# A change to a kernel

A Trainium2 kernel in raw Bass. Each change is traced through the code before it is run; then its result is given, and at the end why.

## The inputs

The reference program's inputs, by name, type and shape:

~~~text
x: float32 [64, 64, 512]
cond_1024: float32 [64, 256]
L0_cond_W3: float32 [256, 512]
L0_cond_b3: float32 [512]
L0_cond_W2: float32 [512, 512]
L0_cond_b2: float32 [512]
L0_ffn_w_up_q: int32 [2048, 512]
L0_ffn_w_up_scale: float32 [2048, 8]
L0_ffn_b_up: float32 [2048]
L0_ffn_w_up_lora_a: float32 [512, 16]
L0_ffn_w_up_lora_b: float32 [16, 2048]
L0_ffn_w_down_q: int32 [512, 2048]
L0_ffn_w_down_scale: float32 [512, 32]
L0_ffn_b_down: float32 [512]
L0_ffn_w_down_lora_a: float32 [2048, 16]
L0_ffn_w_down_lora_b: float32 [16, 512]
~~~

## The kernel

This version passes the check below. Parts that the changes do not touch are left out, as marked.

~~~python
from contextlib import ExitStack
import concourse.bass as bass
from concourse import mybir
P = 128
QUAD = 32
T = 512
ALU = mybir.AluOpType
ACT = mybir.ActivationFunctionType
AXIS_X = mybir.AxisListType.X
F32 = mybir.dt.float32
F32R = mybir.dt.float32r
I32 = mybir.dt.int32
M4, M5, M2, M3, M1, M7, M6 = range(7)
W_PLACE = {M2: 0, M5: 1, M1: 2, M6: 3, M7: 4, M3: 5, M4: 6}
A21, A11, A22, A12 = range(4)
X_PLACE = {M3: 0, M4: 1, M6: 2, M7: 3, M1: 4, M5: 5, M2: 6}
BA, BB, BP, BQ = range(4)
def adaln_ffn(nc, x, small, w2, codes, scales, tables, out):
    SBS, _, KD, _ = x.shape
    D, BATCH = KD * P, SBS * 2 * T // 64
    COLUMNS = 16 + 3 * KD + 4
    KC = (small.shape[1] - COLUMNS) // (BATCH + D)
    NP, NH, SEQ = 8, 16, 64
    PER = T // SEQ
    UNITS = 16
    ZERO_POINT = 7.5
    RING6 = 6
    FIRST = [("U", 0), ("U", 1), ("D", 0, 0), ("D", 0, 1), ("U", 2), ("U", 3), ("D", 1, 0), ("D", 1, 1),
             ("U", 4), ("U", 5), ("D", 2, 0), ("D", 2, 1), ("U", 6), ("U", 7), ("D", 3, 0), ("D", 3, 1)]
    MIDDLE = [("U", 0), ("U", 1), ("U", 2), ("D", 0, 0), ("D", 0, 1), ("U", 3), ("U", 4), ("D", 1, 0), ("D", 1, 1),
              ("U", 5), ("U", 6), ("D", 2, 0), ("D", 2, 1), ("U", 7), ("W", 0), ("W", 1), ("D", 3, 0), ("D", 3, 1)]
    LAST = [("U", 0), ("U", 1), ("U", 2), ("D", 0, 0), ("D", 0, 1), ("U", 3), ("U", 4), ("D", 1, 0), ("D", 1, 1),
            ("U", 5), ("U", 6), ("U", 7), ("D", 2, 0), ("D", 2, 1), ("D", 3, 0), ("D", 3, 1)]
    ON_DVE, ON_ACT, SUMMED = (0, 2, 3, 5, 6), (1, 4, 7), (0, 1, 2, 3, 4, 5, 7, 6)
    def sum_no(s, t):
        return SUMMED.index(t) + 1 if s == 0 else 8 * s + t + 1
    def gate_no(s, t):
        return ON_ACT.index(t) + 1 if s == 0 else len(ON_ACT) + 8 * (s - 1) + t + 1
    def slots(s):
        return MIDDLE if s < SBS - 1 else LAST
    def uid(unit):
        return unit[1] if unit[0] == "U" else NP + 2 * unit[1] + unit[2]
    def chain_no(s, unit):
        return UNITS * (s - 1) + [v for v in slots(s) if v[0] != "W"].index(unit)
    MODULATED = [3, 4, 6, 7, 8, 10, 11, 12]
    def x2_set(s, p):
        return p % 2 + (2 if s == SBS - 1 and p >= NP - 2 else 0)
    def up_no(s, p):
        return NP * (s - 1) + p
    def down_no(s, ph, dd):
        return NP * s + 2 * ph + dd
    FIRST_TILE = {("W", 0, 0): 0, ("W", 0, 1): 4}
    for n, unit in enumerate(FIRST):
        FIRST_TILE[unit] = 8 + 4 * n + (8 if n >= 14 else 0)
    FIRST_TILE[("W", 1, 0)], FIRST_TILE[("W", 1, 1)] = 64, 68
    with ExitStack() as ctx:
# ... lines 57 to 64 left out
        ctx.enter_context(nc.sbuf_tensor("arena", [P, (at - nc.sbuf_base + 3) // 4 + 2], F32))
        def sb(name, shape, dt, over, skip=0):
            return nc.alloc_sbuf_tensor_at(name, shape, dt, offset=place[over] + skip)
# ... lines 68 to 79 left out
        res = sb("res", [P, KD, 2, T], F32, "res")
# ... lines 81 to 83 left out
        s4 = sb("s4", [P, T], F32, "s4")
# ... lines 85 to 105 left out
        whole = [sb(f"whole{v}", [P, 1024], F32, "x2", 32768 + 4096 * v) for v in range(2)] + [sb("whole2", [P, 1024], F32, "codes2")]
        scale = [sb(f"scale{v}", [P, 1024], F32, "x2", 40960 + 4096 * v) for v in range(2)] + [sb("scale2", [P, 1024], F32, "s4")]
        plain = [sb("plain0", [P, 4, 2, 2 * P], F32R, "x2", 49152), sb("plain1", [P, 4, 2, 2 * P], F32R, "ring", 14336 + 4096)]
        full = f[0]
        wide = sb("wide", [P, NH, P], F32R, "f", 8192)
        raw_tables = sb("raw_tables", [P, 2 * D + NH * P], F32, "res")
        THREE = 3 * QUAD
        lora_flat, raw_lora = lora[0:THREE].rearrange("p v d -> p (v d)"), raw_tables[0:THREE, 0:2 * D]
        wide_flat, raw_wide = wide[0:THREE].rearrange("p h c -> p (h c)"), raw_tables[0:THREE, 2 * D:2 * D + NH * P]
        raw_w2 = sb("raw_w2", [P, KD, D], F32, "x2")
        warm = sb("warm", [P, P + T], F32R, "f")
        raw_cond = small_in[:, COLUMNS:COLUMNS + KC * BATCH].rearrange("p (k b) -> p k b", k=KC)
        raw_w3 = small_in[:, COLUMNS + KC * BATCH:].rearrange("p (m k c) -> p m k c", m=KD, k=KC)
        first_columns = COLUMNS + KC * BATCH + KC * P
        made_w = nc.dram_tensor("made_w", [UNITS, P, 7, 4 * P], F32, kind="Internal").ap()
        COPIES = 8
        made_s = nc.dram_tensor("made_s", [UNITS, 2, COPIES, 1024], F32, kind="Internal").ap()
        made_w2 = nc.dram_tensor("made_w2", [KD, P, 2 * D], F32, kind="Internal").ap()
        ps = [ctx.enter_context(nc.psum_tensor(f"ps{b}", [P, T], F32)) for b in range(8)]
        def sem(name):
            return ctx.enter_context(nc.semaphore(name))
        small_loaded, tables_loaded = sem("small_loaded"), sem("tables_loaded")
        rest_loaded, zeroed, warmed = sem("rest_loaded"), sem("zeroed"), sem("warmed")
        x_loaded = [sem(f"x_loaded{t}") for t in range(8)]
        w2_raw = [sem(f"w2_raw{k}") for k in range(KD)]
        code_loaded = [sem(f"code_loaded{v}") for v in range(3)]
        scales_copied, first_scales_copied, w3_loaded = sem("scales_copied"), sem("first_scales_copied"), sem("w3_loaded")
        scale_loaded = [sem(f"scale_loaded{v}") for v in range(3)]
        res_loaded, out_stored = sem("res_loaded"), sem("out_stored")
        w_loaded = [[sem(f"w_loaded{v}_{o}") for o in range(7)] for v in range(2)]
        w2_loaded = [sem(f"w2_loaded{k}") for k in range(KD)]
        w2_stored = sem("w2_stored")
        plain_stored = [sem(f"plain_stored{v}") for v in range(2)]
        made_stored = [sem(f"made_stored{v}") for v in range(2)]
        gate_ready, gate_done, bias_done = sem("gate_ready"), sem("gate_done"), sem("bias_done")
        w2_cast, w2_split, tab_cast, tab_split = sem("w2_cast"), sem("w2_split"), sem("tab_cast"), sem("tab_split")
        x_summed, x_gated, x_shifted = sem("x_summed"), sem("x_gated"), sem("x_shifted")
        x_mod_dve, x_mod_act, x_hi_done, x_split = sem("x_mod_dve"), sem("x_mod_act"), sem("x_hi_done"), sem("x_split")
        w_step, z_ready, z_done = sem("w_step"), sem("z_ready"), sem("z_done")
        x1_summed, x1_hi_done, x1_split = sem("x1_summed"), sem("x1_hi_done"), sem("x1_split")
        x1p_hi_done, x1p_split = sem("x1p_hi_done"), sem("x1p_split")
        dequantized, lora_ready, whole_done = sem("dequantized"), sem("lora_ready"), sem("whole_done")
        plain_hi, plain_split = sem("plain_hi"), sem("plain_split")
        made_summed, made_hi, made_split = sem("made_summed"), sem("made_hi"), sem("made_split")
        tile_done, full_done, x2p_hi_done, x2p_split = (
            sem("tile_done"), sem("full_done"), sem("x2p_hi_done"), sem("x2p_split"))
        prod = [sem(f"prod{o}") for o in range(7)]
        s4_done, e_done, c21_done, t_done = sem("s4_done"), sem("e_done"), sem("c21_done"), sem("t_done")
        relu_done, q_up_done, q_down_done = sem("relu_done"), sem("q_up_done"), sem("q_down_done")
        res_done, res_fixed, res_summed = sem("res_done"), sem("res_fixed"), sem("res_summed")
        x2_summed, x2_hi_done, x2_split = ([sem(f"{name}{v}") for v in range(2)] for name in ("x2_summed", "x2_hi_done", "x2_split"))
        def tile_freed(tile):
            for unit, t0 in FIRST_TILE.items():
                if t0 <= tile < t0 + 4:
                    t = tile - t0
                    if unit[0] == "W":
                        return z_done, 8 * unit[1] + 4 * unit[2] + t + 1
                    if unit[0] == "U":
                        return full_done, 4 * unit[1] + t + 1
                    return res_done, 4 * down_no(0, unit[1], unit[2]) + t + 1
        def wait_bank(eng, bank, s, n):
            if n >= 2:
                before, s0 = slots(s)[n - 2], s
            elif s == 1:
                tile = max(t for t0 in FIRST_TILE.values() for t in range(t0, t0 + 4) if t % RING6 == bank + 4 * (n % 2)) if bank + 4 * (n % 2) < RING6 else None
                if tile is None:
                    eng.wait_ge(whole_done, 2 * UNITS)
                else:
# ... lines 174 to 179 left out
            elif before[0] == "D":
                eng.wait_ge(res_done, 4 * down_no(s0, before[1], before[2]) + (1, 2, 3, 4)[bank])
            elif bank == BB:
                eng.wait_ge(q_up_done, up_no(s0, before[1]) + 1)
            else:
                eng.wait_ge(relu_done, 4 * up_no(s0, before[1]) + (1, 2, 3, 4)[bank])
        def wait_step(eng, s, t):
            j, k = divmod(t, KD)
            if k < KD - 1:
                eng.wait_ge(w_step, 6 * s + 3 * j + k + 1)
            else:
                eng.wait_ge(z_ready, 8 * s + 4 * j + KD)
        def occupant_done(eng, s, n, o):
            if n >= 2 or s > 1:
                before, s0 = (slots(s)[n - 2], s) if n >= 2 else (slots(s - 1)[16 + n], s - 1)
                if before[0] != "W":
                    eng.wait_ge(prod[o], chain_no(s0, before) + 1)
                elif before[1] == 0:
                    if o < 6:
                        wait_step(eng, s0 + 1, KD + o // 2)
                    else:
                        eng.wait_ge(prod[o], chain_no(s0, slots(s0)[n - 4]) + 1)
                elif o < 2:
                    wait_step(eng, s0 + 1, 2 * KD - 1)
                else:
                    eng.wait_ge(prod[o], chain_no(s0, slots(s0)[n - 4]) + 1)
            elif n == 0 and o < 6:
                wait_step(eng, 1, KD + o // 2)
# ... lines 208 to 211 left out
        def ring_round(s, n):
            return sum(1 for s0 in range(1, s + 1) for n0, v in enumerate(slots(s0))
                       if v[0] != "W" and n0 % 2 == n % 2 and (s0, n0) <= (s, n))
        block = ctx.enter_context(nc.Block())
        @block.sync
        def _(sp):
            def load_x(s, t):
                j, k = divmod(t, KD)
                if s > 0:
                    wait_step(sp, s - 1, t)
                sp.dma_start(xt[:, j, k, :], x[s, :, k, j * T:(j + 1) * T]).then_inc(x_loaded[t], 16)
            def load_codes(u):
                if u == 2:
                    sp.wait_ge(gate_ready, KD)
                if u >= 3:
                    sp.wait_ge(made_summed, 4 * (u - 3) + 4)
                    sp.wait_ge(plain_split, u - 3 + 1)
                sp.dma_start(code[u % 3][:], codes[uid(FIRST[u])]).then_inc(code_loaded[u % 3], 16)
            def load_scale(u):
                if u >= 3:
                    sp.wait_ge(dequantized, u - 3 + 1)
                rows = made_s[uid(FIRST[u])].rearrange("h c v -> (h c) v").unsqueeze(1)
                sp.dma_start(scale[u % 3][:], rows.to_broadcast([2 * COPIES, P // 2 // COPIES, 1024])).then_inc(scale_loaded[u % 3], 16)
            def copy_scales(units, copied):
                n = units.stop - units.start
                sp.dma_start(made_s[units], scales[units].unsqueeze(2).to_broadcast([n, 2, COPIES, 1024])).then_inc(copied, 16)
            def store_plain(u):
                sp.wait_ge(plain_split, u + 1)
                sp.dma_start(made_w[uid(FIRST[u]), :, 5:7],
                             plain[u % 2][:, A11:A22 + 1].rearrange("p v h c -> p v (h c)").bitcast(F32)).then_inc(plain_stored[u % 2], 16)
            def store_made(u):
                sp.wait_ge(made_split, u + 1)
                sp.dma_start(made_w[uid(FIRST[u]), :, 0:5],
                             made[:, u % 2].rearrange("p c h v -> p c (h v)").bitcast(F32)).then_inc(made_stored[u % 2], 16)
            def load_unit(s, n):
                unit = slots(s)[n]
                for o in range(7):
                    occupant_done(sp, s, n, o)
                    sp.dma_start(ring[n % 2][:, o].rearrange("p h v -> p (h v)").bitcast(F32),
                                 made_w[uid(unit), :, W_PLACE[o]]).then_inc(w_loaded[n % 2][o], 16)
            def load_w2(s):
                for k, (n, o) in enumerate(((12, M5), (12, M3), (12, M7), (13, M5))):
                    sp.wait_ge(prod[o], chain_no(s, slots(s)[n]) + 1)
                    sp.dma_start(w2_in_ring[k][:].rearrange("p h v -> p (h v)").bitcast(F32),
                                 made_w2[k]).then_inc(w2_loaded[k], 16)
            def load_res(s):
                sp.dma_start(res[:].rearrange("p k j t -> p k (j t)"), x[s]).then_inc(res_loaded, 16)
            def store_out(s, dd):
                sp.wait_ge(res_done, 4 * down_no(s, 3, dd) + 4)
                for a in range(2):
                    sp.dma_start(out[s, :, dd + 2 * a, :], res[:, dd + 2 * a].rearrange("p j t -> p (j t)")).then_inc(out_stored, 16)
            load_x(0, 0)
            sp.dma_start(small_in[:, first_columns:], small[:, first_columns:]).then_inc(w3_loaded, 16)
            for t in range(1, 5):
                load_x(0, t)
            copy_scales(slice(0, 2), first_scales_copied)
            sp.dma_start(raw_tables[0:THREE, 0:2 * D + T], tables[:, 0:2 * D + T]).then_inc(tables_loaded, 16)
            load_x(0, 5)
            load_x(0, 7)
            load_codes(0)
            load_x(0, 6)
            sp.wait_ge(first_scales_copied, 16)
            load_scale(0)
            load_codes(1)
            load_scale(1)
            copy_scales(slice(2, UNITS), scales_copied)
            sp.dma_start(raw_tables[0:THREE, 2 * D + T:], tables[:, 2 * D + T:]).then_inc(rest_loaded, 16)
            load_codes(2)
            sp.wait_ge(scales_copied, 16)
            load_scale(2)
            sp.wait_ge(w2_split, KD)
            for k in range(KD):
                sp.dma_start(made_w2[k], w2_in_ring[k][:].rearrange("p h v -> p (h v)").bitcast(F32)).then_inc(w2_stored, 16)
            load_scale(3)
# ... lines 286 to 300 left out
            sp.wait_ge(w2_stored, 16 * KD)
            for s in range(1, SBS):
                for n, unit in enumerate(slots(s)):
                    if unit == ("W", 0):
# ... lines 305 to 310 left out
                    if n == 2:
                        sp.wait_ge(out_stored, 64 * s)
                        load_res(s)
                    if s < SBS - 1 and n < 8:
                        load_x(s + 1, n)
            s = SBS - 1
            for dd in range(2):
                for t, (a, j) in enumerate(((1, 0), (0, 1)) + (((1, 1), (0, 0)) if dd else ((0, 0), (1, 1)))):
                    sp.wait_ge(res_done, 4 * down_no(s, 3, dd) + t + 1)
                    width = T // 2 if (dd, t) == (1, 3) else T
                    sp.dma_start(out[s, :, dd + 2 * a, j * T:j * T + width], res[:, dd + 2 * a, j, 0:width]).then_inc(out_stored, 16)
            sp.wait_ge(out_stored, 64 * (SBS - 1) + 128 + 16)
        @block.scalar
        def _(act):
            def x_modulate(s, t):
                j, k = divmod(t, KD)
                act.wait_ge(x_gated, gate_no(s, t))
                if s == 0 and t == ON_ACT[0]:
                    act.wait_ge(gate_done, KD + 1)
                for b in range(PER):
                    part = xt[:, j, k, b * SEQ:(b + 1) * SEQ]
                    batch = 2 * PER * s + PER * j + b
                    done = act.activation(part, part, ACT.Identity, bias=gated[:, t, b:b + 1],
                                          scale=gate_n[:, k, batch:batch + 1])
                done.then_inc(x_mod_act, 1)
            def x_high(s, t):
                j, k = divmod(t, KD)
                if s == 0 and t in ON_DVE:
                    act.wait_ge(x_mod_dve, ON_DVE.index(t) + 1)
                else:
                    act.wait_ge(x_mod_act, gate_no(s, t))
                if 8 * s + t >= KD:
                    wait_step(act, *divmod(8 * s + t - KD, 8))
                act.copy(xm_hi[:, k, :], xt[:, j, k, :]).then_inc(x_hi_done, 1)
            def w2_high(k):
                act.wait_ge(w2_raw[k], 16)
                act.copy(w2_in_ring[k][:, 0, :], raw_w2[:, k, :]).then_inc(w2_cast, 1)
            def z_tile(s, j, m, bank):
                act.wait_ge(z_ready, 8 * s + 4 * j + m + 1)
# ... lines 350 to 353 left out
                else:
# ... lines 355 to 357 left out
                    else:
                        act.wait_ge(x2_split[0], 5 * (up_no(s - 1, NP - 2) // 2) + 5)
                act.activation(dest, ps[bank][:], ACT.Relu, bias=b2[:, m:m + 1]).then_inc(z_done, 1)
            def x1_high(s, place, needs):
                act.wait_ge(*needs)
                if s == 1:
                    if place <= 3:
                        act.wait_ge(made_stored[0], 16 * (UNITS // 2))
                    if 3 <= place <= 5:
                        act.wait_ge(made_stored[1], 16 * (UNITS // 2))
                    if place == 6:
                        act.wait_ge(lora_ready, 2 * UNITS)
                act.copy(x1_hi[:, place, :], x1_sum[:, place, :]).then_inc(x1_hi_done, 1)
            def x1_high_last(s):
                x1_high(s, X_PLACE[M6], (x1_summed, 5 * (s - 1) + 5))
            def x1_high_late(s):
                act_x1 = ((M5, (z_done, 8 * s + 8)), (M1, (x1_summed, 5 * (s - 1) + 2)), (M3, (x1_summed, 5 * (s - 1) + 3)),
                          (M7, (x1_summed, 5 * (s - 1) + 4)))
                for o, needs in act_x1:
                    x1_high(s, X_PLACE[o], needs)
            def x1p_high(j, m):
                act.wait_ge(z_done, 4 * j + m + 2)
                act.copy(x1p_hi[:, m:m + 2, j, :], x1p[:, m:m + 2, j, :]).then_inc(x1p_hi_done, 1)
            def plain_high(u):
                act.wait_ge(whole_done, 2 * u + 2)
                if u >= 2:
                    act.wait_ge(tile_done, 4 * (u - 2) + 4)
                    act.wait_ge(plain_stored[u % 2], 16 * (u // 2))
                act.copy(plain[u % 2][:, :, 0, :], whole[u % 3][:].rearrange("p (v c) -> p v c", v=4)).then_inc(plain_hi, 1)
            def made_high(u):
                act.wait_ge(made_summed, 4 * u + 4)
                act.copy(made[:, u % 2, :, 0, :], made_sum[:, u % 2, :, 1, :]).then_inc(made_hi, 1)
# ... lines 390 to 403 left out
            def keep_m4(s, n):
                ci = chain_no(s, slots(s)[n])
                act.wait_ge(prod[M4], ci + 1)
                if ci >= 1:
                    act.wait_ge(e_done, ci)
                act.copy(s4[:], ps[4 * (n % 2) + BA][:]).then_inc(s4_done, 1)
            def keep_c21(s, n):
                ui = up_no(s, slots(s)[n][1])
                act.wait_ge(prod[M2], chain_no(s, slots(s)[n]) + 1)
                if ui >= 1:
                    act.wait_ge(q_up_done, ui)
                act.copy(c21[:], ps[4 * (n % 2) + BA][:]).then_inc(c21_done, 1)
            def relu(s, n, bank):
                unit = slots(s)[n]
# ... lines 418 to 421 left out
                if bank == BA and p < 2:
                    if p == 0:
                        act.wait_ge(x1_summed, 5 * (s - 1) + 5)
                    if s > 1:
                        act.wait_ge(x2_split[p % 2], 5 * (ui // 2))
                act.wait_ge(prod[(M2, M3, M7, M6)[bank]], chain_no(s, unit) + 1)
                a = bank in (BA, BQ)
                act.activation(f[p % 2][:, (3, 0, 2, 1)[bank], :], ps[4 * (n % 2) + bank][:], ACT.Relu,
                               bias=b_up[:, p + NP * a:p + NP * a + 1]).then_inc(relu_done, 1)
            def pass_c11(s, n):
                unit = slots(s)[n]
                act.wait_ge(prod[M1], chain_no(s, unit) + 1)
                wait_bank(act, BQ, s, n)
                act.copy(ps[4 * (n % 2) + BQ][:], ps[4 * (n % 2) + BP][:]).then_inc(q_down_done, 1)
            def free_place(s, p, o):
                if x2_set(s, p) >= 2:
                    act.wait_ge(prod[M6], chain_no(s, ("U", NP - 1)) + 1)
                elif p >= 2:
                    act.wait_ge(prod[o], chain_no(s, ("D", p // 2 - 1, 1)) + 1)
                elif s > 1:
                    act.wait_ge(prod[o], chain_no(s - 1, ("D", 3, 1)) + 1)
                else:
                    act.wait_ge(tile_done, 4 * UNITS)
            def x2_high(s, p, step):
# ... lines 446 to 449 left out
                    act.copy(x2_hi[z][:, 1, :], x2_sum[z][:, 1, :]).then_inc(x2_hi_done[v], 1)
                elif step == 1:
                    act.wait_ge(relu_done, 4 * ui + 4)
                    free_place(s, p, M2)
                    act.copy(x2_hi[z][:, 5:7, :], f[v][:, 1:3, :]).then_inc(x2_hi_done[v], 1)
                elif step == 2:
                    act.wait_ge(x2_summed[v], 4 * (ui // 2) + 2)
                    free_place(s, p, M3)
                    act.copy(x2_hi[z][:, 0, :], x2_sum[z][:, 0, :]).then_inc(x2_hi_done[v], 1)
                elif step == 3:
                    act.wait_ge(x2_summed[v], 4 * (ui // 2) + 3)
                    free_place(s, p, M1)
                    act.copy(x2_hi[z][:, 4, :], x2_sum[z][:, 4, :]).then_inc(x2_hi_done[v], 1)
                else:
                    act.wait_ge(x2_summed[v], 4 * (ui // 2) + 4)
                    free_place(s, p, M6)
                    act.copy(x2_hi[z][:, 2:4, :], x2_sum[z][:, 2:4, :]).then_inc(x2_hi_done[v], 1)
            act.dma_start(small_in[:, 0:first_columns], small[:, 0:first_columns]).then_inc(small_loaded, 16)
            for k in range(KD):
                act.dma_start(raw_w2[:, k, :], w2[:, k, :]).then_inc(w2_raw[k], 16)
            act.wait_ge(small_loaded, 16)
            act.activation(b_spare, b3[:, 0:1], ACT.Relu).then_inc(bias_done, 1)
            def gate_tile(k):
                act.wait_ge(gate_ready, k + 1)
                act.activation(gate[:, k, :], ps[4 + k][:, 0:BATCH], ACT.Relu, bias=b3[:, k:k + 1]).then_inc(gate_done, 1)
            gate_tile(0)
            w2_high(0)
            x_high(0, 0)
            for k in range(1, KD):
                gate_tile(k)
            act.wait_ge(gate_done, KD)
            act.mul(gate_n[:], gate[:], float(SEQ)).then_inc(gate_done, 1)
            w2_high(1)
            x_modulate(0, 1)
            x_high(0, 1)
            w2_high(2)
            x_high(0, 2)
            w2_high(3)
# ... lines 488 to 543 left out
            for s in range(1, SBS):
                last = s == SBS - 1
                before = None if s == 1 else (s - 1, 17)
                for n, unit in enumerate(slots(s)):
# ... lines 548 to 612 left out
                    if n in (2, 6, 10):
                        x2_high(s, n // 2, 2)
                    if n in (4, 8) or n == 12 and not last:
                        x2_high(s, n // 2, 0)
                    if n in (5, 9) or n == 13 and not last:
                        x2_high(s, (n - 1) // 2, 4)
                    if not last and n in (8, 10):
                        x_high(s + 1, {8: 0, 10: 2}[n])
                        x_high(s + 1, {8: 1, 10: 3}[n])
                    before = (s, n)
            act.wait_ge(prod[M1], chain_no(SBS - 1, LAST[-1]) + 1)
            act.copy(s4[:], ps[4 * (before[1] % 2) + BP][:]).then_inc(q_down_done, 1)
            act.wait_ge(res_done, 4 * (down_no(SBS - 1, 3, 1) + 1) + 1)
            act.dma_start(out[SBS - 1, :, 1, T // 2:T], res[:, 1, 0, T // 2:T]).then_inc(out_stored, 16)
        @block.gpsimd
        def _(pool):
            pool.memset(warm[:].bitcast(F32), 0.0).then_inc(zeroed, 1)
            for u in range(UNITS):
                w, to = whole[u % 3][:].rearrange("p (v c) -> p v c", v=4), made_sum[:, u % 2, :, 1, :]
                pool.wait_ge(whole_done, 2 * u + 2)
                if u == 0:
                    pool.wait_ge(x1p_split, KD)
                if u >= 2:
                    pool.wait_ge(made_stored[u % 2], 16 * (u // 2))
                pool.tensor_tensor(to[:, 0:2], w[:, A21:A11 + 1], w[:, A22:A12 + 1], ALU.add).then_inc(made_summed, 1)
                pool.tensor_tensor(to[:, 2], w[:, A11], w[:, A22], ALU.add).then_inc(made_summed, 1)
                pool.tensor_tensor(to[:, 3], w[:, A21], w[:, A11], ALU.subtract).then_inc(made_summed, 1)
                pool.tensor_tensor(to[:, 4], w[:, A12], w[:, A22], ALU.subtract).then_inc(made_summed, 1)
        @block.vector
        def _(dve):
            def w2_low(k):
                dve.wait_ge(w2_cast, k + 1)
                dve.tensor_tensor(w2_in_ring[k][:, 1, :], raw_w2[:, k, :], w2_in_ring[k][:, 0, :].bitcast(F32),
                                  ALU.subtract).then_inc(w2_split, 1)
            def lora_low():
                rows = slice(2 * QUAD, 3 * QUAD)
                dve.wait_ge(tab_cast, 1)
                dve.tensor_tensor(lora_flat[rows, :], raw_lora[rows, :], lora_flat[rows, :].bitcast(F32), ALU.subtract).then_inc(tab_split, 1)
            def wide_low(part, casts):
                rows = slice(QUAD, 2 * QUAD)
                dve.wait_ge(tab_cast, casts)
                dve.tensor_tensor(wide_flat[rows, part], raw_wide[rows, part], wide_flat[rows, part].bitcast(F32),
                                  ALU.subtract).then_inc(tab_split, 1)
            def x_sum(s, t):
                j, k = divmod(t, KD)
                dve.wait_ge(x_loaded[t], 16 * s + 16)
                dve.tensor_reduce(sums[:, t, :], xt[:, j, k, :].rearrange("p (b n) -> p b n", n=SEQ), AXIS_X, ALU.add).then_inc(x_summed, 1)
            def x_gate(s, t):
                j, k = divmod(t, KD)
                if s == 0 and t == ON_ACT[0]:
                    dve.wait_ge(gate_done, KD)
                batch = 2 * PER * s + PER * j
                dve.wait_ge(x_summed, sum_no(s, t))
                dve.tensor_tensor(gated[:, t, :], sums[:, t, :], gate[:, k, batch:batch + PER], ALU.mult).then_inc(x_gated, 1)
            def x_shift(t):
                j, k = divmod(t, KD)
                part = xt[:, j, k, :].rearrange("p (b n) -> p b n", n=SEQ)
                dve.wait_ge(x_summed, sum_no(0, t))
                dve.scalar_tensor_tensor(out=part, in0=part, scalar=float(SEQ),
                                         in1=sums[:, t, :].unsqueeze(2).to_broadcast([P, PER, SEQ]),
                                         op0=ALU.mult, op1=ALU.add).then_inc(x_shifted, 1)
            def x_modulate(t):
                j, k = divmod(t, KD)
                part = xt[:, j, k, :].rearrange("p (b n) -> p b n", n=SEQ)
                dve.wait_ge(x_shifted, ON_DVE.index(t) + 1)
                dve.wait_ge(gate_done, k + 1)
                dve.tensor_tensor(part, part, gate[:, k, PER * j:PER * j + PER].unsqueeze(2).to_broadcast([P, PER, SEQ]),
                                  ALU.mult).then_inc(x_mod_dve, 1)
            def x_low(s, t):
                j, k = divmod(t, KD)
                dve.wait_ge(x_hi_done, 8 * s + t + 1)
                dve.tensor_tensor(xt_lo[:, j, k, :], xt[:, j, k, :], xm_hi[:, k, :].bitcast(F32), ALU.subtract).then_inc(x_split, 1)
            def x1p_low(j, m):
                dve.wait_ge(x1p_hi_done, 2 * j + m // 2 + 1)
                dve.tensor_tensor(x1p_lo[:, m:m + 2, j, :], x1p[:, m:m + 2, j, :], x1p_hi[:, m:m + 2, j, :].bitcast(F32),
                                  ALU.subtract).then_inc(x1p_split, 1)
            def dequantize(u):
                dve.wait_ge(code_loaded[u % 3], 16 * (u // 3) + 16)
                dve.wait_ge(scale_loaded[u % 3], 16 * (u // 3) + 16)
                dve.scalar_tensor_tensor(out=whole[u % 3][:], in0=code[u % 3][:], scalar=-ZERO_POINT, in1=scale[u % 3][:],
                                         op0=ALU.add, op1=ALU.mult).then_inc(dequantized, 1)
            def add_lora(u):
                dve.wait_ge(dequantized, u + 1)
                for i in range(2):
                    part = whole[u % 3][:, T * i:T * i + T]
                    dve.wait_ge(lora_ready, 2 * u + i + 1)
                    dve.tensor_tensor(part, part, ps[6 + i][:], ALU.add).then_inc(whole_done, 1)
            def plain_low(u):
                dve.wait_ge(plain_hi, u + 1)
                dve.tensor_tensor(plain[u % 2][:, :, 1, :], whole[u % 3][:].rearrange("p (v c) -> p v c", v=4),
                                  plain[u % 2][:, :, 0, :].bitcast(F32),
                                  ALU.subtract).then_inc(plain_split, 1)
            def made_low(u):
                dve.wait_ge(made_hi, u + 1)
                dve.tensor_tensor(made[:, u % 2, :, 1, :], made_sum[:, u % 2, :, 1, :], made[:, u % 2, :, 0, :].bitcast(F32),
                                  ALU.subtract).then_inc(made_split, 1)
            def full_low(u, t):
                p = FIRST[u][1]
                j, a = divmod(t, 2)
                r = 4 * p + t
                dve.wait_ge(x2p_hi_done, r + 1)
                dve.tensor_tensor(x2p_lo[:, p % 2, a, j, :], full[:, r % 4, :], x2p_hi[:, p % 2, a, j, :].bitcast(F32),
                                  ALU.subtract).then_inc(x2p_split, 1)
            def add_plain(u, t):
                _, ph, dd = FIRST[u]
                j, a = divmod(t, 2)
                tile = FIRST_TILE[FIRST[u]] + t
                dve.wait_ge(tile_done, 4 * u + t + 1)
                to = res[:, dd + 2 * a, j, :]
                if ph == 0:
                    dve.wait_ge(res_loaded, 16)
                    dve.scalar_tensor_tensor(out=to, in0=ps[tile % RING6][:], scalar=b_down[:, dd + 2 * a:dd + 2 * a + 1], in1=to,
                                             op0=ALU.add, op1=ALU.add).then_inc(res_done, 1)
                else:
                    dve.tensor_tensor(to, ps[tile % RING6][:], to, ALU.add).then_inc(res_done, 1)
            def evacuate(u, t):
                if FIRST[u][0] == "U":
                    full_low(u, t)
                else:
                    add_plain(u, t)
            def x1_total(s, step):
                c12, c21z = fz[:, 0].rearrange("p q t -> p (q t)"), fz[:, 1].rearrange("p q t -> p (q t)")
                c11, c22 = x1_sum[:, X_PLACE[M2], :], x1_sum[:, X_PLACE[M5], :]
                dve.wait_ge(z_done, 8 * s + (4 if step == 0 else 8))
                one, other, op, o = ((c21z, c11, ALU.subtract, M4), (c11, c22, ALU.add, M1), (c12, c22, ALU.subtract, M3),
                                     (c21z, c22, ALU.add, M7), (c11, c12, ALU.add, M6))[step]
                dve.tensor_tensor(x1_sum[:, X_PLACE[o], :], one, other, op).then_inc(x1_summed, 1)
            def x1_totals_late(s):
                for step in (1, 2, 3, 4):
                    x1_total(s, step)
            def x1_lows_early(s):
                x1_low(s, M5, 3)
                x1_low(s, M2, 2)
            def x1_lows_late(s):
                x1_low(s, M3, 5)
                x1_low(s, M1, 4)
                x1_low(s, M7, 6)
                x1_low(s, M6, 7)
            def x1_low(s, o, highs):
                dve.wait_ge(x1_hi_done, 7 * (s - 1) + highs)
                dve.tensor_tensor(x1_lo[:, X_PLACE[o], :], x1_sum[:, X_PLACE[o], :], x1_hi[:, X_PLACE[o], :].bitcast(F32),
                                  ALU.subtract).then_inc(x1_split, 1)
            def share(s, n):
                ci = chain_no(s, slots(s)[n])
                dve.wait_ge(prod[M5], ci + 1)
                dve.wait_ge(s4_done, ci + 1)
                wait_bank(dve, BP, s, n)
                dve.tensor_tensor(ps[4 * (n % 2) + BP][:], s4[:], ps[4 * (n % 2) + BB][:], ALU.subtract).then_inc(e_done, 1)
            def less_c21(s, n):
                ui = up_no(s, slots(s)[n][1])
                dve.wait_ge(prod[M1], chain_no(s, slots(s)[n]) + 1)
                dve.wait_ge(c21_done, ui + 1)
                dve.tensor_tensor(c21[:], ps[4 * (n % 2) + BP][:], c21[:], ALU.subtract).then_inc(t_done, 1)
            def begin_c22(s, n):
                ui = up_no(s, slots(s)[n][1])
                dve.wait_ge(t_done, ui + 1)
                dve.wait_ge(relu_done, 4 * ui + 2)
                wait_bank(dve, BQ, s, n)
                dve.tensor_tensor(ps[4 * (n % 2) + BQ][:], ps[4 * (n % 2) + BB][:], c21[:], ALU.add).then_inc(q_up_done, 1)
            def fix_c22(s, dd):
                to = res[:, dd + 2, 1, :]
                dve.wait_ge(res_loaded, 16 * s + 16)
                dve.tensor_tensor(to, to, res[:, dd, 1, :], ALU.subtract).then_inc(res_fixed, 1)
                dve.wait_ge(res_fixed, 4 * (s - 1) + 2 * dd + 1)
                dve.tensor_tensor(to, to, res[:, dd + 2, 0, :], ALU.add).then_inc(res_fixed, 1)
            def add_res(s, n, bank):
                unit = slots(s)[n]
                _, ph, dd = unit
                dve.wait_ge(prod[(M2, M3, M7, M6)[bank]], chain_no(s, unit) + 1)
                a, j = ((1, 0), (0, 1), (0, 0), (1, 1))[bank]
                to = res[:, dd + 2 * a, j, :]
                if ph == 0:
                    dve.wait_ge(res_fixed, 4 * (s - 1) + 2 * dd + 2)
                    column = b_c22[:, dd:dd + 1] if bank == BQ else b_down[:, dd + 2 * a:dd + 2 * a + 1]
                    dve.scalar_tensor_tensor(out=to, in0=ps[4 * (n % 2) + bank][:], scalar=column, in1=to,
                                             op0=ALU.add, op1=ALU.add).then_inc(res_done, 1)
                else:
                    if ph == 3 and bank == BQ:
                        dve.wait_ge(res_summed, 4 * (s - 1) + 2 * dd + 2)
                    dve.tensor_tensor(to, ps[4 * (n % 2) + bank][:], to, ALU.add).then_inc(res_done, 1)
            def finish_c22(s, dd):
                to = res[:, dd + 2, 1, :]
                dve.wait_ge(res_done, 4 * down_no(s, 3, dd) + 2)
                dve.tensor_tensor(to, to, res[:, dd, 1, :], ALU.add).then_inc(res_summed, 1)
                dve.wait_ge(res_summed, 4 * (s - 1) + 2 * dd + 1)
                dve.tensor_tensor(to, to, res[:, dd + 2, 0, :], ALU.subtract).then_inc(res_summed, 1)
            def free_place(s, p, o):
                if x2_set(s, p) >= 2:
                    dve.wait_ge(prod[M6], chain_no(s, ("U", NP - 1)) + 1)
                elif p >= 2:
                    dve.wait_ge(prod[o], chain_no(s, ("D", p // 2 - 1, 1)) + 1)
                elif s > 1:
                    dve.wait_ge(prod[o], chain_no(s - 1, ("D", 3, 1)) + 1)
                else:
                    dve.wait_ge(tile_done, 4 * UNITS)
                    dve.wait_ge(plain_stored[0], 16 * (UNITS // 2))
                    dve.wait_ge(plain_stored[1], 16 * (UNITS // 2))
                    dve.wait_ge(made_summed, 4 * UNITS)
            def x2_total(s, p, step):
                v, z, ui = p % 2, x2_set(s, p), up_no(s, p)
                c12, c22, c11, c21z = (f[v][:, q, :] for q in range(4))
                dve.wait_ge(relu_done, 4 * ui + (3 if step == 0 else 4))
                free_place(s, p, (M4, M3, M1, M6)[step])
                if step == 0:
                    dve.tensor_tensor(x2_sum[z][:, 1, :], c21z, c11, ALU.subtract).then_inc(x2_summed[v], 1)
                elif step == 1:
                    dve.tensor_tensor(x2_sum[z][:, 0, :], c12, c22, ALU.subtract).then_inc(x2_summed[v], 1)
                elif step == 2:
                    dve.tensor_tensor(x2_sum[z][:, 4, :], c11, c22, ALU.add).then_inc(x2_summed[v], 1)
                else:
                    dve.tensor_tensor(x2_sum[z][:, 2:4, :], f[v][:, 2:4, :], f[v][:, 0:2, :], ALU.add).then_inc(x2_summed[v], 1)
            def x2_low(s, p, step):
                v, z, ui = p % 2, x2_set(s, p), up_no(s, p)
                dve.wait_ge(x2_hi_done[v], 5 * (ui // 2) + step + 1)
                low, high = ((1, 2), (5, 7), (0, 1), (4, 5), (2, 4))[step]
                source = f[v][:, 1:3, :] if step == 1 else x2_sum[z][:, low:high, :]
                dve.tensor_tensor(x2_lo[z][:, low:high, :], source, x2_hi[z][:, low:high, :].bitcast(F32),
                                  ALU.subtract).then_inc(x2_split[v], 1)
            x_sum(0, 0)
            x_shift(0)
            x_modulate(0)
            x_sum(0, 1)
            w2_low(0)
            x_low(0, 0)
            x_gate(0, 1)
            x_sum(0, 2)
            x_shift(2)
            x_modulate(2)
            w2_low(1)
            x_sum(0, 3)
            x_shift(3)
            x_low(0, 1)
            x_modulate(3)
            w2_low(2)
            x_low(0, 2)
            x_sum(0, 4)
            x_gate(0, 4)
            w2_low(3)
            x_low(0, 3)
            x_sum(0, 5)
            x_shift(5)
            x_modulate(5)
            x_low(0, 4)
            x_sum(0, 7)
            x_gate(0, 7)
            lora_low()
            x_low(0, 5)
# ... lines 860 to 872 left out
            dve.scalar_tensor_tensor(out=b_c22, in0=b_down[:, 2:4], scalar=2.0, in1=b_down[:, 0:2], op0=ALU.mult,
                                     op1=ALU.subtract).then_inc(bias_done, 1)
            add_lora(1)
            x1p_low(1, 0)
# ... lines 877 to 909 left out
            for s in range(1, SBS):
                last = s == SBS - 1
                before = None if s == 1 else (s - 1, 17)
                for n, unit in enumerate(slots(s)):
# ... lines 914 to 940 left out
                    if not last and n in MODULATED:
                        x_sum(s + 1, MODULATED.index(n))
                        x_gate(s + 1, MODULATED.index(n))
                    if unit[0] == "D" and unit[1] == 0:
                        fix_c22(s, unit[2])
                    if was[0] == "D":
                        add_res(*before, BP)
                        add_res(*before, BQ)
                    if n == 2:
# ... lines 950 to 952 left out
                    if n in (3, 7, 11):
                        x2_low(s, (n - 1) // 2, 3)
                        x2_low(s, (n - 1) // 2, 4)
                    if n in (5, 9) or n == 13 and not last:
                        for step in (1, 2, 3):
                            x2_low(s, (n - 1) // 2, step)
                    if n == 12 and last:
                        x2_total(s, 6, 0)
                        x2_total(s, 7, 0)
                    if n == 13 and last:
                        x2_low(s, 7, 1)
                        x2_low(s, 6, 2)
                    if n == 14 and last:
                        x2_low(s, 6, 4)
                        x2_low(s, 7, 4)
# ... lines 968 to 970 left out
                        x_low(s + 1, KD + 1)
                        x2_total(s, 7, 1)
                        x2_low(s, 7, 0)
                        x2_low(s, 7, 1)
                        x_low(s + 1, KD + 2)
                        x2_total(s, 7, 2)
                        x2_total(s, 7, 3)
                        x2_low(s, 7, 2)
                        x_low(s + 1, KD + 3)
                    if unit == ("W", 1):
                        x2_low(s, 7, 3)
                        x2_low(s, 7, 4)
                        x1_total(s + 1, 0)
                        x1_low(s + 1, M4, 1)
                    if n == 16:
                        x1_totals_late(s + 1)
                    if unit[0] == "D":
                        add_res(s, n, BA)
                        add_res(s, n, BB)
                    if n == 1:
                        for step in range(4):
                            x2_total(s, 0, step)
                    if n in (2, 6, 10):
                        x2_total(s, n // 2, 1)
                        x2_low(s, n // 2, 0)
                        x2_low(s, n // 2, 1)
                        x2_total(s, n // 2, 2)
                    if n in (4, 8) or n == 12 and not last:
                        x2_total(s, n // 2, 0)
                    if n in (5, 9) or n == 13 and not last:
                        x2_total(s, (n - 1) // 2, 3)
                    if n == 12 and not last:
                        for t in range(KD):
                            x_low(s + 1, t)
                    if n == 12 and last:
                        x2_total(s, 6, 1)
                        x2_total(s, 7, 1)
                        x2_low(s, 6, 0)
                        x2_low(s, 7, 0)
                    if n == 13 and last:
                        x2_low(s, 7, 2)
                        x2_total(s, 6, 3)
                        x2_total(s, 7, 3)
                    if n == 16:
                        x1_lows_early(s + 1)
                    if n == 17:
                        x1_lows_late(s + 1)
                    before = (s, n)
            finish_c22(SBS - 1, 1)
            to = res[:, 3, 1, :]
            dve.wait_ge(q_down_done, down_no(SBS - 1, 3, 1) - 8 + 1)
            dve.wait_ge(res_summed, 4 * (SBS - 2) + 4)
            dve.tensor_tensor(to, to, s4[:], ALU.add).then_inc(res_summed, 1)
            dve.wait_ge(res_summed, 4 * (SBS - 2) + 5)
            to = res[:, 1, 0, :]
            dve.tensor_tensor(to, ps[4 * (before[1] % 2) + BP][:], to, ALU.add).then_inc(res_summed, 1)
            add_res(*before, BQ)
            dve.wait_ge(res_summed, 4 * (SBS - 2) + 6)
            for bank in (BA, BB):
                half = slice(T // 2 * bank, T // 2 * bank + T // 2)
                dve.wait_ge(prod[M7], chain_no(SBS - 1, LAST[-1]) + 1 + bank)
                dve.tensor_tensor(to[:, half], ps[4 - 4 * (before[1] % 2) + bank][:, 0:T // 2], to[:, half], ALU.add).then_inc(res_done, 1)
        @block.tensor
        def _(pe):
            def three_passes(dest, w_hi, w_lo, a_hi, a_lo, start, stop):
                pe.matmul(dest, w_hi, a_hi, start=start, stop=False, skip_group_check=True)
                pe.matmul(dest, w_hi, a_lo, start=False, stop=False, skip_group_check=True)
                return pe.matmul(dest, w_lo, a_hi, start=False, stop=stop, skip_group_check=True)
            def w_tiles(s, j, k, bank_of):
                if s == 0 and j == 0 and k < KD - 1:
                    passes = ((x_hi_done, w2_cast, w2_in_ring[k][:, 0], xm_hi[:, k, :]),
                              (x_hi_done, w2_split, w2_in_ring[k][:, 1], xm_hi[:, k, :]),
                              (x_split, w2_split, w2_in_ring[k][:, 0], xt_lo[:, j, k, :]))
                    for n, (x_ready, w_ready, still, moving) in enumerate(passes):
                        pe.wait_ge(x_ready, k + 1)
                        pe.wait_ge(w_ready, k + 1)
                        for m in range(KD):
                            mm = pe.matmul(ps[bank_of(m)][:], still[:, m * P:(m + 1) * P], moving, start=k == 0 and n == 0,
                                           stop=False, skip_group_check=True)
                    mm.then_inc(w_step, 1)
# ... lines 1051 to 1056 left out
                for m in range(KD):
# ... lines 1058 to 1064 left out
                    cols = slice(m * P, (m + 1) * P)
                    mm = three_passes(ps[bank_of(m)][:], w2_in_ring[k][:, 0, cols], w2_in_ring[k][:, 1, cols],
                                      xm_hi[:, k, :], xt_lo[:, j, k, :], k == 0, k == KD - 1)
                    if k == KD - 1:
# ... lines 1069 to 1135 left out
            def product(s, n, o, bank, start):
# ... lines 1137 to 1141 left out
                for q in range(2):
# ... lines 1143 to 1150 left out
                    mm = three_passes(ps[4 * v + bank][:], w[:, 0], w[:, 1], high, low, start and q == 0, q == 1)
                mm.then_inc(prod[o], 1)
            def head(s, n):
                wait_bank(pe, BA, s, n)
                product(s, n, M4, BA, True)
                wait_bank(pe, BB, s, n)
                product(s, n, M5, BB, True)
            def middle(s, n):
                ci = chain_no(s, slots(s)[n])
                pe.wait_ge(s4_done, ci + 1)
                product(s, n, M2, BA, False)
                pe.wait_ge(e_done, ci + 1)
                product(s, n, M3, BB, False)
                product(s, n, M1, BP, False)
            def tail(s, n):
                unit = slots(s)[n]
                if unit[0] == "U":
                    pe.wait_ge(t_done, up_no(s, unit[1]) + 1)
                    product(s, n, M7, BP, False)
                    pe.wait_ge(q_up_done, up_no(s, unit[1]) + 1)
                    product(s, n, M6, BQ, False)
                else:
                    pe.wait_ge(q_down_done, down_no(s, unit[1], unit[2]) - 8 + 1)
                    product(s, n, M7, BP, False)
                    product(s, n, M6, BQ, False)
            def zeros(count):
                for n in range(count):
                    mm = pe.matmul(ps[3][:], warm[:, 0:P], warm[:, P:P + T], start=True, stop=True)
                mm.then_inc(warmed, 1)
# ... lines 1180 to 1217 left out
            n = len(LAST) - 1
            wait_bank(pe, BQ, SBS - 1, n)
            product(SBS - 1, n, M6, BQ, True)
            pe.wait_ge(q_down_done, down_no(SBS - 1, 3, 1) - 8 + 1)
            v, unit = n % 2, LAST[-1]
            pe.wait_ge(w_loaded[v][M7], 16 * ring_round(SBS - 1, n))
            for bank in (BA, BB):
                wait_bank(pe, bank, SBS - 1, n + 1)
                half = slice(T // 2 * bank, T // 2 * bank + T // 2)
                for q in range(2):
                    z, w = x2_set(SBS - 1, 2 * unit[1] + q), ring[v][:, M7, :, q * P:(q + 1) * P]
                    mm = three_passes(ps[4 - 4 * v + bank][:, 0:T // 2], w[:, 0], w[:, 1], x2_hi[z][:, X_PLACE[M7], half],
                                      x2_lo[z][:, X_PLACE[M7], half], q == 0, q == 1)
                mm.then_inc(prod[M7], 1)
def kernel(**inputs):
    import numpy as np
# ... lines 1234 to 1241 left out
    def tiles(w):
        return w.reshape(-1, P, w.shape[1]).transpose(1, 0, 2)
    def column(b):
        return b.reshape(-1, P).T
    def by_quadrant(w, first):
        out = np.zeros((P, w.shape[1]), np.float32)
        for q in range(3):
            out[q * QUAD + first:q * QUAD + first + w.shape[0]] = w
        return out
# ... lines 1251 to 1267 left out
        "w2": tiles(a["cond_W2"]),
# ... lines 1269 to 1274 left out
    for name, value in arrays.items():
        value = np.ascontiguousarray(value)
        sent[f"in_{name}"] = value
        args.append(nc.dram_tensor(f"in_{name}", value.shape, mybir.dt.from_np(value.dtype), kind="ExternalInput").ap())
    shape = (blocks, P, kd, 2 * T)
    args.append(nc.dram_tensor("out", shape, F32, kind="ExternalOutput").ap())
# ... lines 1281 to 1284 left out
~~~

## The check

Each version is built for the chip and then run in the instruction-level simulator with its race detector on. The run must end, and the outputs must be finite and agree with the reference within bounds. A version can fail by a data race, a semaphore race, a deadlock, NaN or inf, wrong values, a read of memory that it has not written, or a refusal by the build. The simulator fills memory that was never written with NaN and refuses most reads of bytes that still belong to an earlier tile.

## Change 1, to the kernel above

~~~diff
--- before.py
+++ after.py
@@ -264,6 +264,8 @@
             sp.dma_start(small_in[:, first_columns:], small[:, first_columns:]).then_inc(w3_loaded, 16)
             for t in range(1, 5):
                 load_x(0, t)
+                if t < KD:
+                    sp.dma_start(raw_w2[:, t, :], w2[:, t, :]).then_inc(w2_raw[t], 16)
             copy_scales(slice(0, 2), first_scales_copied)
             sp.dma_start(raw_tables[0:THREE, 0:2 * D + T], tables[:, 0:2 * D + T]).then_inc(tables_loaded, 16)
             load_x(0, 5)
@@ -465,8 +467,7 @@
                     free_place(s, p, M6)
                     act.copy(x2_hi[z][:, 2:4, :], x2_sum[z][:, 2:4, :]).then_inc(x2_hi_done[v], 1)
             act.dma_start(small_in[:, 0:first_columns], small[:, 0:first_columns]).then_inc(small_loaded, 16)
-            for k in range(KD):
-                act.dma_start(raw_w2[:, k, :], w2[:, k, :]).then_inc(w2_raw[k], 16)
+            act.dma_start(raw_w2[:, 0, :], w2[:, 0, :]).then_inc(w2_raw[0], 16)
             act.wait_ge(small_loaded, 16)
             act.activation(b_spare, b3[:, 0:1], ACT.Relu).then_inc(bias_done, 1)
             def gate_tile(k):
@@ -796,6 +797,10 @@
                 dve.tensor_tensor(to, to, res[:, dd, 1, :], ALU.add).then_inc(res_summed, 1)
                 dve.wait_ge(res_summed, 4 * (s - 1) + 2 * dd + 1)
                 dve.tensor_tensor(to, to, res[:, dd + 2, 0, :], ALU.subtract).then_inc(res_summed, 1)
+            def less_c21_down(s, dd):
+                dve.wait_ge(res_done, 4 * down_no(s, 3, dd) + 1)
+                to = res[:, dd + 2, 1, :]
+                dve.tensor_tensor(to, to, res[:, dd + 2, 0, :], ALU.subtract).then_inc(res_summed, 1)
             def free_place(s, p, o):
                 if x2_set(s, p) >= 2:
                     dve.wait_ge(prod[M6], chain_no(s, ("U", NP - 1)) + 1)
@@ -833,8 +838,8 @@
             x_modulate(0)
             x_sum(0, 1)
             w2_low(0)
+            x_gate(0, 1)
             x_low(0, 0)
-            x_gate(0, 1)
             x_sum(0, 2)
             x_shift(2)
             x_modulate(2)
@@ -986,6 +991,8 @@
                         x1_totals_late(s + 1)
                     if unit[0] == "D":
                         add_res(s, n, BA)
+                        if unit == LAST[-1] and last:
+                            less_c21_down(s, unit[2])
                         add_res(s, n, BB)
                     if n == 1:
                         for step in range(4):
@@ -1016,20 +1023,21 @@
                     if n == 17:
                         x1_lows_late(s + 1)
                     before = (s, n)
-            finish_c22(SBS - 1, 1)
-            to = res[:, 3, 1, :]
+            to, c11 = res[:, 3, 1, :], res[:, 1, 0, :]
+            dve.wait_ge(res_done, 4 * down_no(SBS - 1, 3, 1) + 2)
+            dve.wait_ge(res_summed, 4 * (SBS - 2) + 3)
+            dve.tensor_tensor(to, to, res[:, 1, 1, :], ALU.add).then_inc(res_summed, 1)
+            dve.wait_ge(prod[M1], chain_no(SBS - 1, LAST[-1]) + 1)
+            dve.tensor_tensor(c11, ps[4 * (before[1] % 2) + BP][:], c11, ALU.add).then_inc(res_summed, 1)
             dve.wait_ge(q_down_done, down_no(SBS - 1, 3, 1) - 8 + 1)
             dve.wait_ge(res_summed, 4 * (SBS - 2) + 4)
             dve.tensor_tensor(to, to, s4[:], ALU.add).then_inc(res_summed, 1)
-            dve.wait_ge(res_summed, 4 * (SBS - 2) + 5)
-            to = res[:, 1, 0, :]
-            dve.tensor_tensor(to, ps[4 * (before[1] % 2) + BP][:], to, ALU.add).then_inc(res_summed, 1)
+            dve.wait_ge(res_summed, 4 * (SBS - 2) + 6)
             add_res(*before, BQ)
-            dve.wait_ge(res_summed, 4 * (SBS - 2) + 6)
             for bank in (BA, BB):
                 half = slice(T // 2 * bank, T // 2 * bank + T // 2)
                 dve.wait_ge(prod[M7], chain_no(SBS - 1, LAST[-1]) + 1 + bank)
-                dve.tensor_tensor(to[:, half], ps[4 - 4 * (before[1] % 2) + bank][:, 0:T // 2], to[:, half], ALU.add).then_inc(res_done, 1)
+                dve.tensor_tensor(c11[:, half], ps[4 - 4 * (before[1] % 2) + bank][:, 0:T // 2], c11[:, half], ALU.add).then_inc(res_done, 1)
         @block.tensor
         def _(pe):
             def three_passes(dest, w_hi, w_lo, a_hi, a_lo, start, stop):
~~~

### Trace

**1. The hunks in order.**
- SP: `raw_w2[:, t, :]` loads for t = 1..3 are slotted between x loads. They touch `raw_w2` and `w2_raw[t]`.
- ACT: the k loop of w2 loads shrinks to k = 0.
- DVE: new helper `less_c21_down` touches `res[:, dd+2, 1]`, `res[:, dd+2, 0]`, `res_done` and `res_summed`.
- DVE: `x_gate(0, 1)` moves before `x_low(0, 0)`. It touches `sums`, `gate`, `gated`, `gate_done` and `x_gated`.
- DVE: `less_c21_down` is called between `add_res(s, n, BA)` and `add_res(s, n, BB)` for the last unit.
- DVE tail: `finish_c22(SBS-1, 1)` is opened up. The read of PSUM bank BP moves ahead of the `q_down_done` wait, under a new `prod[M1]` wait. The name `c11` replaces the second `to`.

**2. The w2 loads.** Is every slice still loaded exactly once? Banks `ps[4 + k]` for k in `range(KD)` and the pairs `x1p_low(1, 0)` fit KD = 4. SP's loop `range(1, 5)` with `t < KD` gives t = 1, 2, 3, and ACT gives 0. Each has its own semaphore, `w2_raw[k]`, incremented once by 16, and `w2_high(k)` waits `w2_raw[k]` at 16. The full 16 means that all data has landed, whichever queue issued the DMA. Nothing printed before these loads on SP waits: `load_x(0, t)` has a wait only for s > 0. The sources and destinations are DRAM and SBUF slices unchanged in shape. `act.wait_ge(w2_raw[k], 16)` closes this place.

**3. The moved `x_gate(0, 1)`.** It waits `gate_done >= 4` (t equals `ON_ACT[0]` = 1) and `x_summed >= sum_no(0, 1)` = 2. The second is met by `x_sum(0, 1)` issued just above. For the first, ACT runs `gate_tile(0)`, `w2_high(0)`, `x_high(0, 0)`, then gate tiles 1..3. `x_high(0, 0)` needs `x_mod_dve >= 1`, and `x_modulate(0)` stands earlier on DVE. Of `gate_done`, that modulate needs only 1.

Can a cycle arise through PE? `gate_tile(k)` waits `gate_ready` k + 1, and the PE lines that raise it are left out (1180 to 1217). A cycle would need PE to place a gate product behind the third pass of `w_tiles(0, 0, 0)`, which waits `x_split >= 1`, now behind `x_gate`. The printed lines do not show that order, so no fault can be charged here. Some risk remains.

The swapped pair shares no bytes: `gated` and `sums` on one side, `xt_lo` and `xt` on the other. `x_high(0, 1)` needs the modulate of tile 1, which the earlier `x_gate` only helps.

**4. The `res_summed` count.** Let B = 4*(SBS-2), the value before the last s. `add_res(*before, BQ)` for ("D", 3, 0) at n = 15 waits B + 2. It stands before the BA call of ("D", 3, 1) in the loop body, so both increments of `finish_c22(s, 0)` precede `less_c21_down`. The new sequence on DVE is:
- `less_c21_down`: B + 3.
- Wait B + 3, add `res[:, 1, 1]`: B + 4.
- c11 add: B + 5.
- Wait B + 4, add `s4`: B + 6.
- Wait B + 6, then `add_res(*before, BQ)`, whose own wait is B + 4.

All of these increments come from DVE, whose queue is strict FIFO by the Trainium skill's TensorE page. No other printed engine waits on this semaphore. The count agrees.

**5. Data order in `res`.** `less_c21_down` waits `res_done >= 4*down_no + 1`, that is, BA has finished `res[:, 3, 0]`. The last earlier write of `res[:, 3, 1]` is the BQ add of ("D", 2, 1), done at n = 14, with an earlier `res_done` increment. So its input is complete. The next add reads `res[:, 1, 1]`, written by BB, under `res_done` + 2.

The arithmetic is the old sum in another order: minus c21, plus c12, plus s4, plus BQ. The DVE writes of `res[:, 3, 1]` are separated by waits at B + 3, B + 4 and B + 6. For `c11` the prior write is the BP add of ("D", 2, 1), also covered by `res_done`. Its own write, B + 5, is covered by the B + 6 wait before the halves. `wait_ge(res_summed, 4 * (SBS - 2) + 6)` closes both tiles.

**6. Stores against these writes.** SP stores `res[:, 3, 0]` at + 1 and `res[:, 1, 1]` at + 2, while the new DVE lines only read them. `res[:, 3, 1]` leaves at + 3, after BQ. The first half of `res[:, 1, 0]` leaves at + 4, and ACT's half at + 5. The halves are the last two increments. No store meets a later write.

**7. The moved PSUM read.** What orders the DVE read of `ps[4 * (before[1] % 2) + BP]`? Here `before[1]` = 15, so the bank is `ps[4 + BP]` = `ps[6]`. ACT has, in unchanged lines:

`act.wait_ge(prod[M1], chain_no(SBS - 1, LAST[-1]) + 1)`
`act.copy(s4[:], ps[4 * (before[1] % 2) + BP][:]).then_inc(q_down_done, 1)`

DVE now has the same `prod[M1]` wait and then `tensor_tensor(c11, ps[6], c11)`. Before the change, DVE reached this read only after `q_down_done`, which that ACT copy raises, so the two reads were serial. After it, the `q_down_done` wait stands one instruction later. The other waits ahead of the read, `res_done` and `res_summed`, are fed by DVE itself. ACT waits for nothing from this DVE add.

So ACT and DVE read all 128 partitions of one bank with no order between them, both released by the same increment.

**8. Does read against read matter?** The bytes are not changed by either, so the value argument alone would allow it. The Trainium skill's PSUM page goes further: every pairing of two different engines on one bank and quadrant raises `PSUM_COLLISION`, a ScalarE read with a VectorE read included, and colliding readers mostly get wrong data.

The neighbouring printed lines keep such pairs apart. `begin_c22` waits `relu_done` 4*ui + 2 before reading BB, which ACT's relu also reads. `pass_c11` reads BP before M7, and `add_res` reads it after M7. The tail was the same until `q_down_done` moved.

**9. The extra instruction's neighbours.** The halves use banks `ps[4 - 4 + bank]` = `ps[0]`, `ps[1]`, clear of `ps[6]`. BQ, `ps[7]`, is read after `prod[M6]`. The c11 add has one PSUM input and one SBUF input, which is legal for VectorE.

**10. Weighing.** Counts, `res` order, stores and loads close. The gate order through unseen PE lines stays a small deadlock risk. The one concrete fault is the unordered ACT and DVE access to `ps[6]`: both wake on `prod[M1]`, and nothing separates them. It would be met late in the run, as a bank conflict, provided the detector counts two reads, which the printed text leaves uncertain. The forecast is a PSUM bank conflict, with a pass as the main alternative.

Verdict before the run: it fails with a data race (chance of passing: 42 in 100).

### Result

The version failed with a data race.

~~~text
PsumBankConflict: PSUM bank conflict (core 0): Activation READ(ps6) and the earlier DVE READ(ps6) both use PSUM bank 6, partitions 0-31, and nothing orders them: the earlier instruction is DVE instruction #724 and engine Activation is only synchronized with DVE instructions through #715.
Prior Instruction I-4580 : DVE TensorTensor wait:S[prod4]>=48 out=[dt.float32@res_73_set+1024:[[4096, 128], [1, 512]]] in=[dt.float32@ps6_set:[[512, 128], [1, 512]], dt.float32@res_73_set+1024:[[4096, 128], [1, 512]]] op=AluOpType.add  update:S[res_summed]++1
Current Instruction I-2666 : ACT TensorCopy wait:S[prod4]>=48 out=[dt.float32@s4_77_set:[[512, 128], [1, 512]]] in=[dt.float32@ps6_set:[[512, 128], [1, 512]]]  update:S[q_down_done]++1
~~~

## Trying a fix

Step 7 found this fault: DVE instruction #724 is the `c11` add and the ACT TensorCopy fills `s4`, both released by `S[prod4]>=48`, the `prod[M1]` count. The repair must order the two `ps6` reads; waiting on `q_down_done` before the add lets ACT read first, as before the change.

~~~diff
--- before.py
+++ after.py
@@ -1028,7 +1028,6 @@
             dve.wait_ge(res_summed, 4 * (SBS - 2) + 3)
             dve.tensor_tensor(to, to, res[:, 1, 1, :], ALU.add).then_inc(res_summed, 1)
-            dve.wait_ge(prod[M1], chain_no(SBS - 1, LAST[-1]) + 1)
+            dve.wait_ge(q_down_done, down_no(SBS - 1, 3, 1) - 8 + 1)
             dve.tensor_tensor(c11, ps[4 * (before[1] % 2) + BP][:], c11, ALU.add).then_inc(res_summed, 1)
-            dve.wait_ge(q_down_done, down_no(SBS - 1, 3, 1) - 8 + 1)
             dve.wait_ge(res_summed, 4 * (SBS - 2) + 4)
             dve.tensor_tensor(to, to, s4[:], ALU.add).then_inc(res_summed, 1)
~~~

The ACT copy raises `q_down_done` on completion, after its own `prod[M1]` wait, so the DVE add now follows both the product and the other read. ACT waits for nothing from this add, so no cycle arises. The `res_summed` increments keep their order and counts. The message comes from the tail, so the earlier moves had not stopped the run by then. A second fault in the last stores or in the sums remains a small risk. Chance of passing: 93 in 100.

The patched version passed the check.

The run confirms the order of the two `ps6` reads and the kept counts; the patched version was not run on a chip. The patch cures the fault and gives up the add's place ahead of the `q_down_done` wait. "ACT waits for nothing from this add" is too wide: after its copy ACT has `act.wait_ge(res_done, 4 * (down_no(SBS - 1, 3, 1) + 1) + 1)`, raised by a half that follows the add. No cycle arises, since the copy stands before that wait.

## Why change 1 failed

The deciding rule is that two engines may not use one PSUM bank and quadrant unordered, reads included; the check enforces it and the Trainium skill's PSUM page states it. Before the change, the `q_down_done` wait stood ahead of the DVE read and kept the pair serial. That page measured a ScalarE read with a VectorE read as an error with mostly wrong data, so a chip is exposed whenever the two overlap.

The trace in hindsight. Step 7 decided it; its sentence "ACT waits for nothing from this DVE add" is too wide in the same way as the one in the try, but that wait stands after the copy and orders neither read. Step 10 left open whether the detector counts two reads; the message shows that it does. Step 3 rested on left-out PE lines for the moved `x_gate(0, 1)`; the patched version keeps that move and passes, so no deadlock came of it in the simulator. Recounted: 48 = 16*(SBS-2) + 15 + 1 gives SBS = 4; the `res_summed` and `res_done` counts of steps 4 to 6 stand, and the patched version keeps them.

To carry over. When a PSUM read is moved ahead of a semaphore wait, check whether that wait was also what kept another engine's read of the same bank apart. Two reads by ScalarE and VectorE of one bank and quadrant need an order as much as a write and a read do.
